# A change to a kernel

A Trainium2 kernel in raw Bass for eight cores. Each change is traced through the code before it is run; then its result is given, and at the end why.

## The inputs

From the reference program:

~~~python
kernel_name = 'mk_seq_postln_d1_jaxref_1024_0f7295'
~~~

The reference program's inputs, by name, type and shape, before any split over the cores:

~~~text
L0_attn_x: float32 [8, 4096, 1024]
L0_attn_Wq: float32 [1024, 1024]
L0_attn_bq: float32 [1024]
L0_attn_Wk: float32 [1024, 1024]
L0_attn_bk: float32 [1024]
L0_attn_Wv: float32 [1024, 1024]
L0_attn_bv: float32 [1024]
L0_attn_Wo: float32 [1024, 1024]
L0_attn_bo: float32 [1024]
L0_ffn_router_indices: int32 [2048, 2]
L0_ffn_routing_weights: float32 [2048, 8]
L0_ffn_gate_up_proj: float32 [8, 1024, 2048]
L0_ffn_gate_up_proj_bias: float32 [8, 2048]
L0_ffn_down_proj: float32 [8, 1024, 1024]
L0_ffn_down_proj_bias: float32 [8, 1024]
~~~

## The kernel

This version passes the check below. Parts that the changes do not touch are left out, as marked.

~~~python
import contextlib
import numpy as np
import ml_dtypes
import concourse.bass as bass
import concourse.mybir as mybir
from concourse.bass_utils import run_bass_kernel_spmd
F32 = mybir.dt.float32
BF16 = mybir.dt.bfloat16
I32 = mybir.dt.int32
AF = mybir.ActivationFunctionType
ALU = mybir.AluOpType
AX = mybir.AxisListType
B = 8
SEQ = 4096
D = 1024
NE = 8
NT = 2048
NQ2 = NT // B
EPS = 1e-5
NEG = -1e30
NSLOT = 10
# ... lines 22 to 30 stand in the diff
        self.slots = []
        self.begin = {}
        self.tend = {}
        self.build()
        self.number()
    def kchunk(self, s, c):
        return 4 * s + c if s < 4 else 16 + 8 * ((s - 4) // 8) + 7 - c
    def last_user(self, n):
        return n // 4 if n < 16 else 4 + n - 16
    def proj(self, n):
        if n < 16:
            out = [Unit("K", n)]
            if n % 4 == 3:
                out.append(Unit("Q2", n // 4))
        else:
            out = [Unit("K", n), Unit("Q", n)]
        return out + [Unit("V", n, 0), Unit("V", n, 1)]
    def s1_side(self, s):
        return [Unit("S1", s, p, qt, c) for p in range(2) for qt in range(2) for c in range(2 * qt + 2)]
    def s1_main(self, s):
        j = 7 - (s - 4) % 8
        return [Unit("S1", s, p, qt, c) for p in range(2) for qt in range(4) for c in range(j + 1)]
    def s1_chunk(self, s, c):
        return [Unit("S1", s, p, qt, c) for p in range(2) for qt in range(4)]
# ... lines 55 to 84 stand in the diff
        for n in range(4):
# ... lines 86 to 105 stand in the diff
        alone(self.s1_chunk(4, 1))
        alone(self.proj(24))
        alone(self.s1_chunk(4, 0) + [Unit("M", 4, 0), Unit("M", 4, 1)])
# ... lines 109 to 134 stand in the diff
            for _ in range(3):
# ... lines 136 to 156 stand in the diff
            if x.kind == "S1":
                self.maxdone[(x.a, x.b)] = x
        self.max_order = sorted(self.maxdone, key=lambda y: self.maxdone[y].u)
        self.max_count = {y: i + 1 for i, y in enumerate(self.max_order)}
def qbuf(s):
    return 3 if s >= 4 and (s - 4) % 8 == 0 else s % 3
def qturn(s):
    if qbuf(s) == 3:
        return (s - 4) // 8
    return sum(1 for x in range(s) if qbuf(x) == qbuf(s))
# ... lines 167 to 182 left out
def build_program():
    od = Order()
    nc = bass.Bass("TRN2", target_bir_lowering=False)
    es = contextlib.ExitStack()
    io = {n: nc.dram_tensor(n, shape, dt, kind="ExternalInput").ap() for n, (shape, dt) in INPUTS.items()}
# ... lines 188 to 190 left out
        return nc.dram_tensor(name, shape, dt, kind="Internal").ap()
# ... lines 192 to 196 left out
    def sb(name, shape, dt):
        return es.enter_context(nc.sbuf_tensor(name, shape, dt))
    def sem(name):
        return es.enter_context(nc.semaphore(name))
    KP = sb("KP", [128, NSLOT * 4 * 512], BF16)
    VP = sb("VP", [128, NSLOT * 4 * 384], BF16)
    QP = sb("QP", [128, 4 * 4 * 512], BF16)
    XT = [sb(f"XT{i}", [128, 4096], BF16) for i in range(2)]
    WK = [sb(f"WK{i}", [128, 2048], BF16) for i in range(2)]
    WQ = [sb(f"WQ{i}", [128, 2048], BF16) for i in range(2)]
    WV = [sb(f"WV{i}", [128, 2048], BF16) for i in range(2)]
    TAB = [sb(f"TAB{i}", [128, 1536], BF16) for i in range(2)]
# ... lines 209 to 217 stand in the diff
    XN = [sb(f"XN{i}", [128, 1024], F32) for i in range(3)]
    HB = sb("HB", [128, 4096], BF16)
    ACC = sb("ACC", [128, 2048], F32)
    FT = sb("FT", [128, 1024], BF16)
    SG = sb("SG", [128, 256], F32)
    MASKD = sb("MASKD", [128, 128], BF16)
    TRINEG = sb("TRINEG", [128, 128], BF16)
    SIDENEG = sb("SIDENEG", [128, 16], BF16)
    IDENT = sb("IDENT", [128, 128], BF16)
    MX = sb("MX", [128, 3 * 128], F32)
    MZ = sb("MZ", [128, 2 * 8 * 65], BF16)
# ... lines 229 to 235 left out
    STAT = sb("STAT", [128, 100], F32)
    EPSC = sb("EPSC", [128, 3], F32)
    XQ, H1T = HB[:, 0:2048], HB[:, 0:2048]
    BVB, INTT, CXS = HB[:, 2048:3072], HB[:, 2048:4096], HB[:, 2048:4096]
# ... lines 240 to 247 stand in the diff
    qp = QP[:, :].rearrange("p (b h c) -> p b h c", b=4, h=4)
    mx = MX[:, :].rearrange("p (b h q c) -> p b h q c", b=3, h=4, q=4)
    mz = MZ[:, :].rearrange("p (b h q z) -> p b h q z", b=2, h=2, q=4)
    mrow = mz[:, :, :, :, 64]
    VO = (0, 64, 192, 256)
    s_c, s_mk, s_bo = sem("consts"), sem("masks_side"), sem("bo_ld")
    s_zr = sem("zero_rows")
    s_xc = [sem(f"xcast{i}") for i in range(12)]
    s_xq = sem("xq_t")
    s_wk = [sem(f"wk{i}") for i in range(2)]
    s_wq = [sem(f"wq{i}") for i in range(2)]
    s_wv = [sem(f"wv{i}") for i in range(2)]
    s_wo = sem("wo_ld")
# ... lines 261 to 264 left out
    s_kp = [sem(f"kp{i}") for i in range(NSLOT)]
    s_qst = [sem(f"qst{i}") for i in range(4)]
    s_qp = [sem(f"qp{i}") for i in range(4)]
    s_cs = [[sem(f"cs{i}_{p}") for p in range(2)] for i in range(2)]
    s_cx = sem("cx_ld")
    s_xn = [sem(f"xn{i}") for i in range(3)]
    s_os = [sem(f"os{i}") for i in range(3)]
    s_fw = [sem(f"fw{i}") for i in range(4)]
    s_h1d, s_h1t = sem("h1_st"), sem("h1_t")
    s_dnb = [sem(f"dnb{i}") for i in range(2)]
    s_of = sem("of_st")
# ... lines 276 to 283 stand in the diff
    s_exp, s_eo, s_va, s_sg, s_on, s_fo = (sem("probs"), sem("eo"), sem("vals"), sem("exp_gate"), sem("out_n"),
                                           sem("ffn_n"))
    s_la, s_fa = sem("ln_exp"), sem("ffn_ln_exp")
    s_row = sem("max_row")
    s_lse = sem("ln_sum")
    s_lg = sem("ln_gate")
    s_xb, s_dt, s_dm = sem("xbias"), sem("down_bias_part"), sem("down_bias")
    def wi_of(n):
        return n // 4 if n < 16 else 4 + (n - 16) // 8
    def last_unit_of_w(wi):
        return od.find[("V", 4 * wi + 3 if wi < 4 else 16 + 8 * (wi - 4) + 7, 1, 0, 0)]
# ... lines 295 to 303 stand in the diff
            e.wait_ge(s_eo, 2 * y.rope + 2)
        elif y.kind == "V":
            e.wait_ge(s_va, 2 * y.i + 2)
        elif y.kind == "G":
            e.wait_ge(s_gu, 3 * y.i + 2)
        elif y.kind == "D":
            e.wait_ge(s_da, 2 * y.i + 2)
        elif y.kind == "O":
            e.wait_ge(s_oh, y.i + 1)
        elif y.kind == "M":
            e.wait_ge(s_row, y.i + 1)
        else:
            e.wait_ge(s_bias, 1)
    def pe_x(e, n):
        if n < 2:
            e.wait_ge(s_xs[n], 16)
        else:
# ... lines 321 to 440 stand in the diff
            return 16 * kt, 256
        return max(0, 128 * (kt - 4 * (7 - (s - 4) % 8))), 512
    def pe_scores(e, t):
        s, h, kt, first, last = od.steps[t]
        n = od.kchunk(s, kt // 4)
        c0, nq = span(s, kt)
        b = qbuf(s)
# ... lines 448 to 487 stand in the diff
    rope_at, tail_at, dev_at, scale_at, out_at = {}, {}, {}, {}, {}
    for x in od.units:
        if x.rope >= 0:
            rope_at.setdefault(x.slot + LAG, []).append(x)
        if x.kind == "G":
            tail_at.setdefault(x.slot + 4, []).append(x)
        if x.kind == "O":
# ... lines 495 to 509 stand in the diff
        e.tensor_reduce(mx[:, m, 2 * p:2 * p + 2, qt, c],
                        aux[:, :].rearrange("p (b n) -> p b n", b=2)[:, :, 0:cols],
                        axis=AX.X, op=ALU.max).then_inc(s_mx, 1)
        if od.maxdone[(s, p)] is x:
# ... lines 514 to 528 left out
    def dve_rope(e, x):
        r = x.rope
        e.wait_ge(s_eo, 2 * r + 2)
        if x.kind == "Q2":
            nq = 256
            e.wait_ge(s_tabq, 16 * (x.a + 1))
            tab = TABQ
        else:
            nq = 512
            e.wait_ge(s_tab[x.a % 2], 16 * (x.a // 2 + 1))
            tab = TAB[x.a % 2]
        st = ST[r % 2]
        if r >= 2:
            y = od.ropes[r - 2]
            if y.kind == "K":
                e.wait_ge(s_kp[y.a % NSLOT], 64 * (y.a // NSLOT + 1))
            else:
# ... lines 546 to 558 stand in the diff
        nq = 256 if s < 4 else 512
        lo, hi = (0, 64) if h % 2 == 0 else (64, 128)
        ct = CT[b // 2 % 2]
        if b >= 4:
            k = b // 2 - 2
# ... lines 564 to 573 stand in the diff
            e.wait_ge(s_int, x.i)
        e.tensor_scalar(G1, aux[:, 0:256], BGU[:, col:col + 1], 7.0, ALU.add, ALU.min).then_inc(s_gu, 1)
        e.tensor_scalar(U1, aux[:, 512:768], BGU[:, col + 8:col + 9], 7.0, ALU.add, ALU.min).then_inc(s_gu, 1)
        e.wait_ge(s_gu, 3 * x.i + 2)
        e.tensor_scalar(U1, U1, -7.0, None, ALU.max).then_inc(s_gu, 1)
    def dve_glu_tail(e, x):
        e.wait_ge(s_sg, 2 * x.i + 2)
        e.tensor_tensor(GL, SG[:, :], G1, ALU.mult).then_inc(s_gl, 1)
        e.wait_ge(s_gl, x.i + 1)
        if x.b == 0 and x.a > 0:
            e.wait_ge(s_u, od.find[("D", x.a - 1, 3, 0, 0)].u + 1)
# ... lines 585 to 591 stand in the diff
            e.wait_ge(s_cf, 5)
        elif x.i >= 4:
            e.wait_ge(s_da, 2 * x.i - 6)
        for u in range(2):
            a = ACC[:, 1024 * u + 256 * x.b:1024 * u + 256 * (x.b + 1)]
            e.scalar_tensor_tensor(a, aux[:, 512 * u:512 * u + 256], COEF[:, 16 + 8 * u + x.a:17 + 8 * u + x.a],
                                   a, ALU.mult, ALU.add).then_inc(s_da, 1)
    def dve_rows(e, src, st, chain, n):
# ... lines 600 to 602 left out
        e.bn_aggr(st[:, 12:14], st[:, 0:12].rearrange("p (a b) -> p a b", b=6)).then_inc(chain, 1)
# ... lines 604 to 606 left out
        return o if o < 2 else 2 + 2 * (o - 2)
    def dve_out(e, x):
        o = x.i
# ... lines 610 to 616 stand in the diff
        dve_rows(e, xn, STAT[:, 20 * (o % 3):20 * (o % 3) + 20], s_ln, 3 * o)
    def dve_scale(e, x):
        o = x.i
        st = STAT[:, 20 * (o % 3):20 * (o % 3) + 20]
        e.wait_ge(s_la, la0(o + 1))
        if o >= 2:
            e.tensor_tensor(st[:, 14:15], st[:, 14:15], st[:, 18:19], ALU.mult).then_inc(s_lr, 1)
# ... lines 624 to 626 left out
    def dve_coef(e):
# ... lines 628 to 634 left out
            e.tensor_scalar(c, IOTA[:, :], COEF[:, 49 + 2 * u:50 + 2 * u], None, ALU.is_equal).then_inc(s_cf, 1)
        e.wait_ge(s_cf, 3)
        e.tensor_tensor(COEF[:, 0:16], COEF[:, 0:16], COEF[:, 16:32], ALU.add).then_inc(s_cf, 1)
# ... lines 638 to 650 stand in the diff
                dve_norm(e, x)
            for x in units:
                if x.kind == "S1":
# ... lines 654 to 658 left out
                elif x.kind == "O":
                    dve_out(e, x)
# ... lines 661 to 667 stand in the diff
                dve_scale(e, x)
            if k == ffn_slot:
# ... lines 670 to 672 left out
            if k == ffn_slot + 2:
                for u in range(2):
                    st = STAT[:, 60 + 20 * u:80 + 20 * u]
                    e.wait_ge(s_fa, 2 * u + 2)
# ... lines 677 to 683 stand in the diff
            e.wait_ge(s_u, x.u + 1)
            e.activation(qp[64:65, qbuf(s), 2 * p:2 * p + 2, 0:nq],
                         aux[64:65, :].rearrange("p (h c) -> p h c", h=2)[:, :, 0:nq], AF.Copy).then_inc(s_row, 1)
        elif x.rope >= 0:
            nq = 256 if x.kind == "Q2" else 512
            g = x.a if x.kind == "Q2" else wi_of(x.a) % 4
# ... lines 690 to 696 stand in the diff
        elif x.kind == "V":
            n, half = x.a, x.b
            e.wait_ge(s_u, x.u + 1)
            if n >= NSLOT:
                e.wait_ge(s_pv, od.tend[od.last_user(n - NSLOT)])
            elif x.i == 0:
                e.wait_ge(s_one, 1)
# ... lines 704 to 707 left out
    def act_recip(e, t, part):
        s, h = od.steps[t][0:2]
        b = 4 * s + h
        nq = 256 if s < 4 else 512
# ... lines 712 to 724 stand in the diff
        n = la0(o)
        e.wait_ge(s_ln, 3 * o + 3)
        e.activation(st[:, 16:17], st[:, 13:14], AF.Ln, bias=EPSC[:, 0:1]).then_inc(s_la, 1)
        e.wait_ge(s_la, n + 1)
        if o >= 2:
            e.activation(st[:, 17:18], st[:, 16:17], AF.Exp, scale=-1.0).then_inc(s_la, 1)
        e.activation(st[:, 14:15], st[:, 16:17], AF.Exp, scale=-0.5).then_inc(s_la, 1)
# ... lines 732 to 736 left out
    def act_out(e, x):
        o = x.i
        st = STAT[:, 20 * (o % 3):20 * (o % 3) + 20]
# ... lines 740 to 744 left out
        e.activation(dst, XN[o % 3][:, :], AF.Identity, bias=st[:, 15:16], scale=st[:, 14:15]).then_inc(s_on, 1)
    def scalar_program(e):
# ... lines 747 to 749 left out
        glu = {}
        for x in od.units:
# ... lines 752 to 765 stand in the diff
                act_recip(e, x, 1)
            for part, x in glu.get(k, ()):
                if part == 0:
# ... lines 769 to 771 left out
                    e.activation(SG[:, :], G1, AF.Exp, scale=-1.702).then_inc(s_sg, 1)
# ... lines 773 to 784 left out
            if k == ffn_slot + 1:
                for u in range(2):
                    st = STAT[:, 60 + 20 * u:80 + 20 * u]
# ... lines 788 to 791 left out
            if k == ffn_slot + 3:
                for u in range(2):
                    a = ACC[:, 1024 * u:1024 * (u + 1)]
                    st = STAT[:, 60 + 20 * u:80 + 20 * u]
# ... lines 796 to 821 left out
        src = io["gu"][ex, i] if i < 8 else io["dn"][ex, i - 8]
        e.dma_start(FW[:, 2048 * (pc % 4):2048 * (pc % 4 + 1)], src).then_inc(s_fw[pc % 4], 16)
    def pool_program(e):
# ... lines 825 to 842 left out
        for wi in range(2, 8):
# ... lines 844 to 849 left out
        for pc in range(96):
# ... lines 851 to 858 left out
        for k in range(len(od.slots)):
            for what, x in todo.get(k, ()):
# ... lines 861 to 872 left out
                else:
# ... lines 874 to 879 left out
                    for ex in range(NE):
                        row = XN[ex % 2]
                        e.wait_ge(s_dnb[ex % 2], 16 * (ex // 2 + 1))
                        for u in range(2):
# ... lines 884 to 889 left out
                            e.tensor_tensor(a, XN[2][:, :], a, ALU.add).then_inc(s_dm, 1)
    def sp_x(e, n):
# ... lines 892 to 894 left out
        if n >= 2:
            e.wait_ge(s_xc[ci], 16)
            e.wait_ge(s_u, od.find[("V", n - 2, 1, 0, 0)].u + 1)
# ... lines 898 to 911 stand in the diff
                e.wait_ge(s_one, 1)
            for pr in range(2):
                for hh in range(2):
                    e.dma_start(kp[0:64, n % NSLOT, 2 * pr + hh, :],
# ... lines 916 to 922 stand in the diff
                                st[64 * hh:64 * (hh + 1), nq * pr:nq * (pr + 1)]).then_inc(s_qst[s % 4], 16)
    def sp_q(e, s):
        b = qbuf(s)
# ... lines 926 to 931 stand in the diff
        e.dma_start(qp[0:65, b, :, 0:nq], q_d[s, :, :, 0:nq].rearrange("h p c -> p h c")).then_inc(s_qp[b], 16)
    def sp_ctx(e, t):
        s, h, kt, first, last = od.steps[t]
        b = 4 * s + h
        g = s if s < 4 else (s - 4) // 8
        kk = g + 4 * (h // 2)
        e.wait_ge(s_norm, b + 1)
# ... lines 939 to 942 left out
        nq = 256 if s < 4 else 512
        e.dma_start(dst, CT[b // 2 % 2][:, 0:nq]).then_inc(s_cs[s % 2][h // 2], 16)
    def sync_program(e):
# ... lines 946 to 958 left out
        def at(k, what, x):
            todo.setdefault(max(0, k), []).append((what, x))
        for n in range(1, 48):
            at(0 if n < 2 else od.find[("V", n - 2, 1, 0, 0)].slot + 3, "x", n)
        for x in od.ropes:
# ... lines 964 to 970 left out
            elif x.kind == "Q" and x.a == 17:
                at(x.slot + LAG + 3, "q", 5)
        for s in range(6, 36):
            if qbuf(s) == 3:
# ... lines 975 to 990 stand in the diff
        at(side + 7, "h1t", 0)
        for ex in range(NE):
            at(side + 8 + 8 * ex, "dnb", ex)
        at(ffn_slot + 4, "of", 0)
        for k in range(len(od.slots) + 12):
            for what, x in todo.get(k, ()):
# ... lines 997 to 1000 left out
                elif what == "q":
                    sp_q(e, x)
# ... lines 1003 to 1009 stand in the diff
                    if o >= 5:
                        e.wait_ge(s_os[o % 3], 16 * ((o - 2) // 3))
                    elif o >= 2:
                        e.wait_ge(s_dm, 16)
                    src = io["xq"][128 * o:128 * (o + 1), :] if o < 2 else \
                        io["x"][512 * (7 - (x.a - 4) % 8) + 128 * x.b:512 * (7 - (x.a - 4) % 8) + 128 * (x.b + 1), :]
                    e.dma_start(XN[o % 3][:, :], src).then_inc(s_xn[o % 3], 16)
# ... lines 1017 to 1086 left out
    tab = np.concatenate([cs, sn, cs], axis=3).astype(bf)
# ... lines 1088 to 1161 left out
~~~

## The check

Each version is built for the chip and then run in the instruction-level simulator with its race detector on. The run must end, and the outputs must be finite and agree with the reference within bounds. A version can fail by a data race, a semaphore race, a deadlock, NaN or inf, wrong values, a read of memory that it has not written, or a refusal by the build. The simulator fills memory that was never written with NaN and refuses most reads of bytes that still belong to an earlier tile.

## Change 1, to the kernel above

~~~diff
--- before.py
+++ after.py
@@ -22,9 +22,11 @@
 LNEXP_SET = 6
 _NC_CACHE = {}
 class Unit:
+    PARTS = {"K": 4, "Q": 4, "Q2": 2, "V": 2, "B": 4, "O": 4, "G": 2, "D": 2, "S1": 1, "M": 1}
     def __init__(self, kind, a=0, b=0, c=0, d=0):
         self.kind, self.a, self.b, self.c, self.d = kind, a, b, c, d
-        self.u = self.i = self.slot = self.rope = -1
+        self.u = self.i = self.slot = self.slot0 = self.rope = self.bank = -1
+        self.prev = None
 class Order:
     def __init__(self):
         self.steps = []
@@ -55,30 +57,37 @@
     def build(self):
         def alone(units):
             for x in units:
-                self.slots.append((None, [x]))
-        def block(s, placed, nxt=None, own=True):
+                self.slots.append((None, [(x, p, Unit.PARTS[x.kind]) for p in range(Unit.PARTS[x.kind])]))
+        def block(s, longs, short, nxt=None, own=True):
             if s < 4:
-                kts = [list(range(16))] * 4
+                kts = list(range(16))
             else:
                 j = 7 - (s - 4) % 8
-                order = [4 * c + i for c in range(j - 1, -1, -1) for i in range(4)] + [4 * j + i for i in range(4)]
-                kts = [order] * 4
-            n = 4 * len(kts[0])
+                kts = [4 * c + i for c in range(j - 1, -1, -1) for i in range(4)] + [4 * j + i for i in range(4)]
+            n = 4 * len(kts)
+            longs = [x for _, x in sorted(longs, key=lambda y: y[0])]
+            parts = [(x, p, Unit.PARTS[x.kind]) for x in longs for p in range(Unit.PARTS[x.kind])]
+            lo = 0.25 if longs and longs[0].kind == "O" and s > 28 else 0.0
+            items = [(lo + (0.97 - lo) * (i + 0.5) / len(parts), 2, x) for i, x in enumerate(parts)]
+            items += [(share, 1, (x, 0, 1)) for share, x in short]
+            items.sort(key=lambda y: y[0])
             at = [[] for _ in range(n)]
-            for share, x in sorted(placed, key=lambda y: y[0]):
-                at[min(n - 1, int(share * n))].append(x)
+            total, sofar = sum(c for _, c, _ in items), 0
+            for share, c, x in items:
+                k = int((n - 1) * (sofar + 0.5 * c) / total)
+                at[max(k, min(n - 1, int(share * n)) if lo else 0)].append(x)
+                sofar += c
             if own:
-                at[3].append(Unit("M", s, 1))
+                at[3].append((Unit("M", s, 1), 0, 1))
             if nxt is not None:
-                last = max([i for i in range(n) for x in at[i] if (x.kind, x.a, x.b) == ("S1", nxt, 0)] + [0])
-                at[min(n - 2, last + 3)].append(Unit("M", nxt, 0))
+                last = max([i for i in range(n) for x, _, _ in at[i] if (x.kind, x.a, x.b) == ("S1", nxt, 0)] + [0])
+                assert last < n - 4
+                at[min(n - 4, last + 3)].append((Unit("M", nxt, 0), 0, 1))
             self.begin[s] = len(self.slots)
-            k = 0
             for h in range(4):
-                for kt in kts[h]:
-                    self.steps.append((s, h, kt, kt == kts[h][0], kt == kts[h][-1]))
-                    self.slots.append((len(self.steps) - 1, at[k]))
-                    k += 1
+                for i, kt in enumerate(kts):
+                    self.steps.append((s, h, kt, i == 0, i == len(kts) - 1))
+                    self.slots.append((len(self.steps) - 1, at[h * len(kts) + i]))
             self.tend[s] = len(self.steps)
         def even(units, lo, hi):
             return [(lo + (hi - lo) * (i + 0.5) / len(units), x) for i, x in enumerate(units)]
@@ -86,20 +95,18 @@
             alone(self.proj(n))
         alone(self.s1_side(0) + [Unit("M", 0, 0), Unit("M", 0, 1)])
         for s in range(4):
-            placed = []
+            longs, short = [], []
             if s < 3:
                 pr = [x for n in range(4 * s + 4, 4 * s + 8) for x in self.proj(n)]
-                placed += even(pr, 0, 0.7)
-                placed += even(self.s1_side(s + 1), 0.75, 1.0)
-                if s == 1:
-                    placed += [(0.5, Unit("B"))]
+                longs += even(pr + [Unit("B")] if s == 1 else pr, 0, 1)
+                short += even(self.s1_side(s + 1), 0.72, 0.95)
             else:
                 for n in range(16, 22):
                     f = (n - 16) / 6
-                    placed += even(self.proj(n), f, f + 1 / 6)
+                    longs += even(self.proj(n), f, f + 1 / 6)
                     if n > 16:
-                        placed += even(self.s1_chunk(4, 7 - (n - 17)), f, f + 1 / 6)
-            block(s, placed, s + 1 if s < 3 else None, s > 0)
+                        short += even(self.s1_chunk(4, 7 - (n - 17)), f, f + 1 / 6)
+            block(s, longs, short, s + 1 if s < 3 else None, s > 0)
         alone(self.proj(22))
         alone(self.s1_chunk(4, 2))
         alone(self.proj(23))
@@ -109,26 +116,30 @@
         pieces = [Unit("G", e, i) if i < 8 else Unit("D", e, i - 8) for e in range(NE) for i in range(12)]
         for m in range(32):
             s, g, j = 4 + m, m // 8, 7 - m % 8
-            placed = []
+            longs, short = [], []
             if m + 9 < 32:
-                placed += even(self.proj(16 + m + 9), 0, 0.6)
+                longs += even(self.proj(16 + m + 9), 0, 0.9)
             if j > 0:
-                placed += even(self.s1_main(s + 1), 0, 0.9)
+                short += even(self.s1_main(s + 1), 0, 0.9)
             if g < 3:
                 nxt = 4 + 8 * (g + 1)
                 if j == 6:
-                    placed += even(self.s1_chunk(nxt, 7) + self.s1_chunk(nxt, 6), 0.3, 0.95)
-                elif j < 6:
-                    placed += even(self.s1_chunk(nxt, j), 0.3, 0.95)
+                    short += even(self.s1_chunk(nxt, 7) + self.s1_chunk(nxt, 6), 0.3, 0.95)
+                elif 0 < j < 6:
+                    short += even(self.s1_chunk(nxt, j), 0.3, 0.95)
+                elif j == 0:
+                    short += even(self.s1_chunk(nxt, j), 0.1, 0.85)
             if m == 0:
-                placed += [(0.25, Unit("O", 3, 0)), (0.3, Unit("O", 3, 1))]
-            if 1 <= m <= 24:
-                placed += even(pieces[4 * (m - 1):4 * m], 0, 1)
+                longs += [(0.25, Unit("O", 3, 0)), (0.3, Unit("O", 3, 1))]
+            else:
+                longs += even(pieces[:j + 1], 0, 1) if pieces else []
+                pieces = pieces[j + 1:]
             if m >= 25:
-                placed += even([Unit("O", s - 1, qt) for qt in range(4)], 0.2, 1.0)
-            block(s, placed, s + 1 if m < 31 else None, m > 0)
+                longs += even([Unit("O", s - 1, qt) for qt in range(4)], 0.2, 1.0)
+            block(s, longs, short, s + 1 if m < 31 else None, m > 0)
+        assert not pieces
         self.begin[36] = len(self.slots)
-        for _ in range(6):
+        for _ in range(8):
             self.slots.append((None, []))
         for qt in range(4):
             alone([Unit("O", 35, qt)])
@@ -136,21 +147,37 @@
                 self.slots.append((None, []))
         for _ in range(6):
             self.slots.append((None, []))
+    def ahead(self, k, n):
+        t = self.slots[k][0]
+        while n > 0 and self.slot_of.get(t + 1) == k + 1:
+            t, k, n = t + 1, k + 1, n - 1
+        return t
     def number(self):
         self.units = []
         count = {}
         self.find = {}
         self.rope_at, self.late = {}, {}
         ropes = 0
-        for k, (_, units) in enumerate(self.slots):
-            for x in units:
-                x.u, x.slot = len(self.units), k
-                x.i = count.get(x.kind, 0)
-                count[x.kind] = x.i + 1
-                self.units.append(x)
-                self.find[(x.kind, x.a, x.b, x.c, x.d)] = x
-                if x.kind in ("K", "Q", "Q2"):
-                    x.rope, ropes = ropes, ropes + 1
+        self.done = [[] for _ in self.slots]
+        held, last, flip = [None, None], [None, None], 0
+        for k, (_, parts) in enumerate(self.slots):
+            for x, p, n in parts:
+                if p == 0:
+                    x.bank = 1 - flip if held[1 - flip] is None else flip
+                    assert held[x.bank] is None
+                    x.slot0, x.prev, flip = k, last[x.bank], x.bank
+                    held[x.bank] = last[x.bank] = x
+                if p == n - 1:
+                    held[x.bank] = None
+                    x.u, x.slot = len(self.units), k
+                    x.i = count.get(x.kind, 0)
+                    count[x.kind] = x.i + 1
+                    self.units.append(x)
+                    self.done[k].append(x)
+                    self.find[(x.kind, x.a, x.b, x.c, x.d)] = x
+                    if x.kind in ("K", "Q", "Q2"):
+                        x.rope, ropes = ropes, ropes + 1
+        self.slot_of = {t: k for k, (t, _) in enumerate(self.slots) if t is not None}
         self.ropes = [x for x in self.units if x.rope >= 0]
         self.maxdone = {}
         for x in self.units:
@@ -209,9 +236,10 @@
     TABQ = sb("TABQ", [128, 768], BF16)
     P = [sb(f"P{i}", [128, 512], BF16) for i in range(3)]
     EO = sb("EO", [128, 1024], BF16)
-    T = sb("T", [128, 2048], BF16)
+    T = sb("T", [128, 1024], BF16)
     ST = [sb(f"ST{i}", [128, 1024], BF16) for i in range(2)]
     CT = [sb(f"CT{i}", [128, 512], BF16) for i in range(2)]
+    CXB = sb("CXB", [128, 512], F32)
     REC = sb("REC", [128, 512], F32)
     FW = sb("FW", [128, 8192], BF16)
     BIASB = sb("BIASB", [128, 1024], F32)
@@ -240,8 +268,8 @@
     MASKS = FT[:, :]
     G1, U1, GL = FT[:, 0:256], FT[:, 256:512], FT[:, 512:768]
     WO = FW[:, :].rearrange("p (k c) -> p k c", k=8)
-    S2 = [es.enter_context(nc.psum_tensor(f"S2_{i}", [128, 512], F32)) for i in range(2)]
-    CTX = [es.enter_context(nc.psum_tensor(f"CTX{i}", [128, 512], F32)) for i in range(2)]
+    S2 = [es.enter_context(nc.psum_tensor(f"S2_{i}", [128, 512], F32)) for i in range(3)]
+    CTX = es.enter_context(nc.psum_tensor("CTX", [128, 512], F32))
     AUX = [es.enter_context(nc.psum_tensor(f"AUX{i}", [128, 1024], F32)) for i in range(2)]
     kp = KP[:, :].rearrange("p (s h c) -> p s h c", s=NSLOT, h=4)
     vp = VP[:, :].rearrange("p (s k c) -> p s k c", s=NSLOT, k=4)
@@ -276,8 +304,8 @@
     s_u, s_s2, s_pv = sem("unit"), sem("scores"), sem("ctx")
     s_one, s_bvb, s_bias = sem("ones"), sem("bvb"), sem("biasb")
     s_rope, s_mx, s_m = sem("rope"), sem("rowmax_part"), sem("rowmax")
-    s_rec, s_norm = sem("recip"), sem("norm")
-    s_zero = sem("zero_strips")
+    s_cp, s_rec, s_norm = sem("ctx_copy"), sem("recip"), sem("norm")
+    s_zero, s_qz = sem("zero_strips"), sem("zero_rows_q")
     s_oh, s_ln, s_lr = sem("resid"), sem("ln"), sem("ln_scale")
     s_gu, s_gl, s_int, s_da = sem("gate_up"), sem("glu"), sem("inter"), sem("down_acc")
     s_cf, s_fl, s_fr = sem("coef"), sem("ffn_ln"), sem("ffn_scale")
@@ -295,9 +323,9 @@
     def sname(n):
         return 4 + n - 16
     def pe_bank(e, x):
-        if x.u < 2:
+        y = x.prev
+        if y is None:
             return
-        y = od.units[x.u - 2]
         if y.kind == "S1":
             e.wait_ge(s_mx, y.i + 1)
         elif y.kind in ("K", "Q", "Q2"):
@@ -321,120 +349,112 @@
             e.wait_ge(s_xt[n % 2], 16 * (n // 2))
     def s1_cols(x):
         return 128 * (x.c + 1) if x.a >= 4 and x.d == 7 - (x.a - 4) % 8 else 512
-    def pe_unit(e, x):
-        aux = AUX[x.u % 2]
-        pe_bank(e, x)
-        if x.kind == "S1":
-            s, p, qt, c = x.a, x.b, x.c, x.d
-            n = od.kchunk(s, c)
-            e.wait_ge(s_qp[qbuf(s)], 16 * (qturn(s) + 1))
-            e.wait_ge(s_kp[n % NSLOT], 64 * (n // NSLOT + 1))
-            e.wait_ge(s_one, 1)
-            cols = s1_cols(x)
-            masked = c >= 2 * qt if s < 4 else c == 7 - (s - 4) % 8
-            if s < 4 and x.i == 0:
-                e.wait_ge(s_mk, 16)
-            for hh in range(2):
-                h = 2 * p + hh
-                i = e.matmul(aux[:, 512 * hh:512 * hh + cols],
-                             qp[0:65, qbuf(s), h, 128 * qt:128 * (qt + 1)], kp[0:65, n % NSLOT, h, 0:cols],
-                             start=True, stop=not masked)
-                if masked and s < 4:
-                    i = e.matmul(aux[:, 512 * hh:512 * (hh + 1)], IDENT[:, :],
-                                 MASKS[:, 512 * (c - 2 * qt):512 * (c - 2 * qt + 1)], start=False, stop=True)
-                elif masked:
-                    i = e.matmul(aux[:, 512 * hh + cols - 128:512 * hh + cols], IDENT[:, :], MASKD[:, :],
-                                 start=False, stop=True)
-            i.then_inc(s_u, 1)
-        elif x.kind in ("K", "Q", "Q2"):
-            if x.kind == "Q2":
-                wi, nq = x.a, 256
-                e.wait_ge(s_xq, 16)
-                src = XQ
-                e.wait_ge(s_wq[wi % 2], 16 * (wi // 2 + 1))
-                w = WQ[wi % 2]
-            else:
-                n, nq = x.a, 512
-                wi = wi_of(n)
-                pe_x(e, n)
-                src = XT[n % 2][:, :]
-                if x.kind == "K":
-                    e.wait_ge(s_wk[wi % 2], 16 * (wi // 2 + 1))
-                    w = WK[wi % 2]
-                else:
-                    e.wait_ge(s_wq[wi % 2], 16 * (wi // 2 + 1))
-                    w = WQ[wi % 2]
-            for half in range(2):
-                for k in range(8):
-                    i = e.matmul(aux[:, 512 * half:512 * half + nq],
-                                 w[:, 256 * k + 128 * half:256 * k + 128 * (half + 1)],
-                                 src[:, nq * k:nq * (k + 1)], start=(k == 0), stop=(k == 7))
-            i.then_inc(s_u, 1)
-        elif x.kind == "V":
-            n, half = x.a, x.b
-            wi = wi_of(n)
-            pe_x(e, n)
-            e.wait_ge(s_wv[wi % 2], 16 * (wi // 2 + 1))
-            for kk in range(2):
-                t0 = 128 * (2 * half + kk)
-                for k in range(8):
-                    i = e.matmul(aux[:, 512 * kk:512 * kk + 256],
-                                 XT[n % 2][:, 512 * k + t0:512 * k + t0 + 128],
-                                 WV[wi % 2][:, 256 * k:256 * (k + 1)], start=(k == 0), stop=(k == 7))
-            i.then_inc(s_u, 1)
-        elif x.kind == "M":
-            s, p = x.a, x.b
-            e.wait_ge(s_m, od.max_count[(s, p)])
-            e.wait_ge(s_zero, 1)
-            for hh in range(2):
-                for qt in range(2 if s < 4 else 4):
-                    i = e.matmul(aux[0:65, 512 * hh + 128 * qt:512 * hh + 128 * (qt + 1)],
-                                 mz[:, od.max_count[(s, p)] % 2, hh, qt, :], IDENT[:, :], start=True, stop=True)
-            i.then_inc(s_u, 1)
+    def pe_maxima(e, x):
+        s, p, qt, c = x.a, x.b, x.c, x.d
+        aux = AUX[x.bank]
+        n = od.kchunk(s, c)
+        e.wait_ge(s_qp[qbuf(s)], 16 * (qturn(s) + 1))
+        e.wait_ge(s_kp[n % NSLOT], 64 * (n // NSLOT + 1))
+        e.wait_ge(s_one, 1)
+        cols = s1_cols(x)
+        masked = c >= 2 * qt if s < 4 else c == 7 - (s - 4) % 8
+        if s < 4 and x.i == 0:
+            e.wait_ge(s_mk, 16)
+        for hh in range(2):
+            h = 2 * p + hh
+            i = e.matmul(aux[:, 512 * hh:512 * hh + cols],
+                         qp[:, qbuf(s), h, 128 * qt:128 * (qt + 1)], kp[:, n % NSLOT, h, 0:cols],
+                         start=True, stop=not masked)
+            if masked and s < 4:
+                i = e.matmul(aux[:, 512 * hh:512 * (hh + 1)], IDENT[:, :],
+                             MASKS[:, 512 * (c - 2 * qt):512 * (c - 2 * qt + 1)], start=False, stop=True)
+            elif masked:
+                i = e.matmul(aux[:, 512 * hh + cols - 128:512 * hh + cols], IDENT[:, :], MASKD[:, :],
+                             start=False, stop=True)
+        i.then_inc(s_u, 1)
+    def pe_turn(e, x):
+        s, p = x.a, x.b
+        e.wait_ge(s_m, od.max_count[(s, p)])
+        e.wait_ge(s_zero, 1)
+        for hh in range(2):
+            for qt in range(2 if s < 4 else 4):
+                i = e.matmul(AUX[x.bank][0:65, 512 * hh + 128 * qt:512 * hh + 128 * (qt + 1)],
+                             mz[:, od.max_count[(s, p)] % 2, hh, qt, :], IDENT[:, :], start=True, stop=True)
+        i.then_inc(s_u, 1)
+    def pe_waits(e, x):
+        if x.kind == "Q2":
+            e.wait_ge(s_xq, 16)
+            e.wait_ge(s_wq[x.a % 2], 16 * (x.a // 2 + 1))
+        elif x.kind in ("K", "Q", "V"):
+            wi = wi_of(x.a)
+            pe_x(e, x.a)
+            w = s_wk if x.kind == "K" else s_wq if x.kind == "Q" else s_wv
+            e.wait_ge(w[wi % 2], 16 * (wi // 2 + 1))
         elif x.kind == "B":
             e.wait_ge(s_bvb, 1)
             e.wait_ge(s_wo, 16)
-            for half in range(2):
-                for k in range(8):
-                    i = e.matmul(aux[:, 512 * half:512 * (half + 1)], BVB[:, 128 * k:128 * (k + 1)],
-                                 WO[:, k, 512 * half:512 * (half + 1)], start=(k == 0), stop=(k == 7))
-            i.then_inc(s_u, 1)
+        elif x.kind == "O" and x.a < 4:
+            e.wait_ge(s_cx, 16)
+            e.wait_ge(s_wo, 16)
         elif x.kind == "O":
-            s, qt = x.a, x.b
-            if s < 4:
-                e.wait_ge(s_cx, 16)
-                cx = CXS.rearrange("p (k c) -> p k c", k=8)
-                e.wait_ge(s_wo, 16)
-            else:
-                e.wait_ge(s_cx, 16 * (s - 28 + 2))
-                cx = HB[:, :].rearrange("p (k c) -> p k c", k=8)
-                e.wait_ge(s_wo, 32)
-            for half in range(2):
-                for k in range(8):
-                    i = e.matmul(aux[:, 512 * half:512 * (half + 1)], cx[:, k, 128 * qt:128 * (qt + 1)],
-                                 WO[:, k, 512 * half:512 * (half + 1)], start=(k == 0), stop=(k == 7))
-            i.then_inc(s_u, 1)
+            e.wait_ge(s_cx, 16 * (x.a - 28 + 2))
+            e.wait_ge(s_wo, 32)
         elif x.kind == "G":
             pc = 12 * x.a + x.b
             e.wait_ge(s_fw[pc % 4], 16 * (pc // 4 + 1))
             e.wait_ge(s_h1t, 128)
-            w = FW[:, 2048 * (pc % 4):2048 * (pc % 4 + 1)]
-            for half in range(2):
-                for k in range(8):
-                    i = e.matmul(aux[:, 512 * half:512 * half + 256],
-                                 w[:, 256 * k + 128 * half:256 * k + 128 * (half + 1)],
-                                 H1T[:, 256 * k:256 * (k + 1)], start=(k == 0), stop=(k == 7))
-            i.then_inc(s_u, 1)
         else:
             pc = 12 * x.a + 8 + x.b
             e.wait_ge(s_fw[pc % 4], 16 * (pc // 4 + 1))
             e.wait_ge(s_int, 8 * (x.a + 1))
-            w = FW[:, 2048 * (pc % 4):2048 * (pc % 4 + 1)]
-            for u in range(2):
-                for k in range(8):
-                    i = e.matmul(aux[:, 512 * u:512 * u + 256],
-                                 INTT[:, 256 * k + 128 * u:256 * k + 128 * (u + 1)],
+    def pe_unit(e, x, part, parts):
+        aux = AUX[x.bank]
+        if part == 0:
+            pe_bank(e, x)
+        if x.kind == "S1":
+            pe_maxima(e, x)
+            return
+        if x.kind == "M":
+            pe_turn(e, x)
+            return
+        if part == 0:
+            pe_waits(e, x)
+        for half in range(2):
+            for k in range(8):
+                if (8 * half + k) * parts // 16 != part:
+                    continue
+                if x.kind in ("K", "Q", "Q2"):
+                    wi, nq = (x.a, 256) if x.kind == "Q2" else (wi_of(x.a), 512)
+                    src = XQ if x.kind == "Q2" else XT[x.a % 2][:, :]
+                    w = WK[wi % 2] if x.kind == "K" else WQ[wi % 2]
+                    i = e.matmul(aux[:, 512 * half:512 * half + nq],
+                                 w[:, 256 * k + 128 * half:256 * k + 128 * (half + 1)],
+                                 src[:, nq * k:nq * (k + 1)], start=(k == 0), stop=(k == 7))
+                elif x.kind == "V":
+                    t0 = 128 * (2 * x.b + half)
+                    i = e.matmul(aux[:, 512 * half:512 * half + 256],
+                                 XT[x.a % 2][:, 512 * k + t0:512 * k + t0 + 128],
+                                 WV[wi_of(x.a) % 2][:, 256 * k:256 * (k + 1)], start=(k == 0), stop=(k == 7))
+                elif x.kind == "B":
+                    i = e.matmul(aux[:, 512 * half:512 * (half + 1)], BVB[:, 128 * k:128 * (k + 1)],
+                                 WO[:, k, 512 * half:512 * (half + 1)], start=(k == 0), stop=(k == 7))
+                elif x.kind == "O":
+                    cx = (CXS if x.a < 4 else HB[:, :]).rearrange("p (k c) -> p k c", k=8)
+                    i = e.matmul(aux[:, 512 * half:512 * (half + 1)], cx[:, k, 128 * x.b:128 * (x.b + 1)],
+                                 WO[:, k, 512 * half:512 * (half + 1)], start=(k == 0), stop=(k == 7))
+                elif x.kind == "G":
+                    pc = 12 * x.a + x.b
+                    w = FW[:, 2048 * (pc % 4):2048 * (pc % 4 + 1)]
+                    i = e.matmul(aux[:, 512 * half:512 * half + 256],
+                                 w[:, 256 * k + 128 * half:256 * k + 128 * (half + 1)],
+                                 H1T[:, 256 * k:256 * (k + 1)], start=(k == 0), stop=(k == 7))
+                else:
+                    pc = 12 * x.a + 8 + x.b
+                    w = FW[:, 2048 * (pc % 4):2048 * (pc % 4 + 1)]
+                    i = e.matmul(aux[:, 512 * half:512 * half + 256],
+                                 INTT[:, 256 * k + 128 * half:256 * k + 128 * (half + 1)],
                                  w[:, 256 * k:256 * (k + 1)], start=(k == 0), stop=(k == 7))
+        if part == parts - 1:
             i.then_inc(s_u, 1)
     def span(s, kt):
         if s < 4:
@@ -448,40 +468,37 @@
         if first:
             e.wait_ge(s_row, od.find[("M", s, h // 2, 0, 0)].i + 1)
         e.wait_ge(s_kp[n % NSLOT], 64 * (n // NSLOT + 1))
-        if t >= 2:
-            e.wait_ge(s_exp, t - 1)
+        if t >= 3:
+            e.wait_ge(s_exp, t - 2)
         diag = s < 4 or kt >= 4 * (7 - (s - 4) % 8)
-        i = e.matmul(S2[t % 2][:, c0:nq], kp[0:65, n % NSLOT, h, 128 * (kt % 4):128 * (kt % 4 + 1)],
-                     qp[0:65, b, h, c0:nq], start=True, stop=not diag)
+        i = e.matmul(S2[t % 3][:, c0:nq], kp[:, n % NSLOT, h, 128 * (kt % 4):128 * (kt % 4 + 1)],
+                     qp[:, b, h, c0:nq], start=True, stop=not diag)
         if diag and s < 4:
-            i = e.matmul(S2[t % 2][:, c0:c0 + 16], IDENT[:, :], SIDENEG[:, :], start=False, stop=True)
+            i = e.matmul(S2[t % 3][:, c0:c0 + 16], IDENT[:, :], SIDENEG[:, :], start=False, stop=True)
         elif diag:
-            i = e.matmul(S2[t % 2][:, c0:c0 + 128], IDENT[:, :], TRINEG[:, :], start=False, stop=True)
+            i = e.matmul(S2[t % 3][:, c0:c0 + 128], IDENT[:, :], TRINEG[:, :], start=False, stop=True)
         i.then_inc(s_s2, 1)
     def pe_ctx(e, t):
         s, h, kt, first, last = od.steps[t]
         n = od.kchunk(s, kt // 4)
         c0, nq = span(s, kt)
         b = 4 * s + h
-        if first and b >= 2:
-            e.wait_ge(s_norm, b - 1)
+        if first and b >= 1:
+            e.wait_ge(s_cp, b)
         e.wait_ge(s_va, 2 * (2 * n + kt % 4 // 2) + 2)
         e.wait_ge(s_exp, t + 1)
-        e.matmul(CTX[b % 2][:, c0:nq], vp[:, n % NSLOT, kt % 4, VO[h]:VO[h] + 128],
+        e.matmul(CTX[:, c0:nq], vp[:, n % NSLOT, kt % 4, VO[h]:VO[h] + 128],
                  P[t % 3][:, c0:nq], start=first, stop=last).then_inc(s_pv, 1)
     def tensor_program(e):
         e.wait_ge(s_c, 16 * 12)
         ahead = 0
-        for k, (t, units) in enumerate(od.slots):
+        for k, (t, parts) in enumerate(od.slots):
             if t is not None:
-                while ahead <= t:
+                while ahead <= od.ahead(k, 2):
                     pe_scores(e, ahead)
                     ahead += 1
-                if k + 1 < len(od.slots) and od.slots[k + 1][0] is not None:
-                    pe_scores(e, ahead)
-                    ahead += 1
-            for x in units:
-                pe_unit(e, x)
+            for x, part, n in parts:
+                pe_unit(e, x, part, n)
             if t is not None:
                 pe_ctx(e, t)
     LAG = 2
@@ -495,15 +512,16 @@
             dev_at.setdefault(x.slot + 1, []).append(x)
             scale_at.setdefault(x.slot + 2, []).append(x)
             out_at.setdefault(x.slot + 3, []).append(x)
-    norm_at = {}
+    norm_at, copy_at = {}, {}
     for k, (t, _) in enumerate(od.slots):
         if t is not None and od.steps[t][4]:
-            norm_at[k + 3] = [t]
+            copy_at[k + 1] = t
+            norm_at[k + 4] = [t]
     last_d = od.units[max(x.u for x in od.units if x.kind == "D")]
     ffn_slot = last_d.slot + LAG
     def dve_max(e, x):
         s, p, qt, c = x.a, x.b, x.c, x.d
-        aux = AUX[x.u % 2]
+        aux = AUX[x.bank]
         e.wait_ge(s_u, x.u + 1)
         m = mbuf(s)
         cols = s1_cols(x)
@@ -546,13 +564,23 @@
                 s = y.a if y.kind == "Q2" else sname(y.a)
                 e.wait_ge(s_qst[s % 4], 64 * (s // 4 + 1))
         if r > 0:
-            e.wait_ge(s_rope, 3 * r)
-        e.tensor_tensor(T[:, 0:2 * nq], EO[:, 0:2 * nq], tab[:, 0:2 * nq], ALU.mult).then_inc(s_rope, 1)
-        e.tensor_tensor(T[:, 2 * nq:4 * nq], EO[:, 0:2 * nq], tab[:, nq:3 * nq], ALU.mult).then_inc(s_rope, 1)
-        e.wait_ge(s_rope, 3 * r + 2)
-        t4 = T[:, 0:4 * nq].rearrange("p (a b c) -> p a b c", a=2, b=2)
-        e.tensor_tensor(st[:, 0:2 * nq].rearrange("p (a c) -> p a c", a=2), t4[:, :, 0, :], t4[:, :, 1, :],
-                        ALU.subtract).then_inc(s_rope, 1)
+            e.wait_ge(s_rope, 4 * r)
+        t2 = T[:, 0:2 * nq]
+        e.tensor_tensor(t2, EO[:, 0:2 * nq], tab[:, 0:2 * nq], ALU.mult).then_inc(s_rope, 1)
+        e.wait_ge(s_rope, 4 * r + 1)
+        e.tensor_tensor(st[:, 0:nq], t2[:, 0:nq], t2[:, nq:2 * nq], ALU.subtract).then_inc(s_rope, 1)
+        e.wait_ge(s_rope, 4 * r + 2)
+        e.tensor_tensor(t2, EO[:, 0:2 * nq], tab[:, nq:3 * nq], ALU.mult).then_inc(s_rope, 1)
+        e.wait_ge(s_rope, 4 * r + 3)
+        e.tensor_tensor(st[:, nq:2 * nq], t2[:, 0:nq], t2[:, nq:2 * nq], ALU.subtract).then_inc(s_rope, 1)
+    def dve_copy(e, t):
+        s, h, kt, first, last = od.steps[t]
+        b = 4 * s + h
+        nq = 256 if s < 4 else 512
+        e.wait_ge(s_pv, t + 1)
+        if b >= 1:
+            e.wait_ge(s_norm, b)
+        e.tensor_copy(CXB[:, 0:nq], CTX[:, 0:nq]).then_inc(s_cp, 1)
     def dve_norm(e, t):
         s, h, kt, first, last = od.steps[t]
         b = 4 * s + h
@@ -564,10 +592,10 @@
             sk = k // 2
             e.wait_ge(s_cs[sk % 2][k % 2], 16 * (sk // 2 + 1))
         e.wait_ge(s_rec, b + 1)
-        e.tensor_tensor(ct[lo:hi, 0:nq], CTX[b % 2][lo:hi, 0:nq], REC[lo:hi, 0:nq],
+        e.tensor_tensor(ct[lo:hi, 0:nq], CXB[lo:hi, 0:nq], REC[lo:hi, 0:nq],
                         ALU.mult).then_inc(s_norm, 1)
     def dve_glu(e, x):
-        aux = AUX[x.u % 2]
+        aux = AUX[x.bank]
         e.wait_ge(s_u, x.u + 1)
         col = 16 * x.a + x.b
         if x.i > 0:
@@ -585,7 +613,7 @@
         e.scalar_tensor_tensor(INTT[:, 256 * x.b:256 * (x.b + 1)], U1, 1.0, GL,
                                ALU.add, ALU.mult).then_inc(s_int, 1)
     def dve_down(e, x):
-        aux = AUX[x.u % 2]
+        aux = AUX[x.bank]
         e.wait_ge(s_u, x.u + 1)
         if x.i == 0:
             e.wait_ge(s_dm, 16)
@@ -610,7 +638,7 @@
         xn = XN[o % 3]
         e.wait_ge(s_u, x.u + 1)
         e.wait_ge(s_xb, o + 1)
-        e.tensor_tensor(xn[:, :], AUX[x.u % 2][:, :], xn[:, :], ALU.add).then_inc(s_oh, 1)
+        e.tensor_tensor(xn[:, :], AUX[x.bank][:, :], xn[:, :], ALU.add).then_inc(s_oh, 1)
         e.wait_ge(s_oh, o + 1)
         if o >= 3:
             e.wait_ge(s_on, o - 2)
@@ -638,13 +666,16 @@
         e.wait_ge(s_cf, 4)
         e.tensor_tensor(COEF[:, 16:32], COEF[:, 0:16], RW[:, :], ALU.mult).then_inc(s_cf, 1)
     def vector_program(e):
-        e.memset(KP[64:65, :], -1.0)
+        e.memset(QP[64:128, :], 0.0).then_inc(s_qz, 1)
+        e.memset(KP[64:128, :], -1.0)
         e.memset(VP[:, :].rearrange("p (k x) -> p k x", x=192)[:, :, 64:128], 1.0).then_inc(s_one, 1)
         e.memset(mz[:, :, :, :, 0:64], 0.0).then_inc(s_zero, 1)
         dve_coef(e)
         e.tensor_copy(BVB.rearrange("p (k c) -> p k c", k=8),
                       BV[:, :].unsqueeze(2).to_broadcast([128, 8, 128])).then_inc(s_bvb, 1)
-        for k, (t, units) in enumerate(od.slots):
+        for k, units in enumerate(od.done):
+            if k in copy_at:
+                dve_copy(e, copy_at[k])
             for x in tail_at.get(k, ()):
                 dve_glu_tail(e, x)
             for x in norm_at.get(k, ()):
@@ -661,7 +692,7 @@
                 elif x.kind == "B":
                     e.wait_ge(s_u, x.u + 1)
                     e.wait_ge(s_bo, 16)
-                    e.tensor_tensor(BIASB[:, :], AUX[x.u % 2][:, :], BIASB[:, :], ALU.add).then_inc(s_bias, 1)
+                    e.tensor_tensor(BIASB[:, :], AUX[x.bank][:, :], BIASB[:, :], ALU.add).then_inc(s_bias, 1)
             for x in rope_at.get(k, ()):
                 dve_rope(e, x)
             for x in scale_at.get(k, ()):
@@ -677,7 +708,7 @@
                     e.scalar_tensor_tensor(st[:, 15:16], st[:, 12:13], -1.0, st[:, 14:15],
                                            ALU.mult, ALU.mult).then_inc(s_fr, 1)
     def act_unit(e, x):
-        aux = AUX[x.u % 2]
+        aux = AUX[x.bank]
         if x.kind == "M":
             s, p = x.a, x.b
             nq = 256 if s < 4 else 512
@@ -690,7 +721,7 @@
             col = (0 if x.kind == "K" else 8) + 2 * g
             e.wait_ge(s_u, x.u + 1)
             if x.rope > 0:
-                e.wait_ge(s_rope, 3 * x.rope - 1)
+                e.wait_ge(s_rope, 4 * x.rope - 1)
             for half in range(2):
                 e.activation(EO[:, nq * half:nq * (half + 1)], aux[:, 512 * half:512 * half + nq], AF.Identity,
                              bias=BKQ[:, col + half:col + half + 1]).then_inc(s_eo, 1)
@@ -712,13 +743,20 @@
         lo, hi = (0, 64) if h % 2 == 0 else (64, 128)
         sl, sh = (64, 128) if h % 2 == 0 else (0, 64)
         if part == 0:
-            e.wait_ge(s_pv, t + 1)
+            e.wait_ge(s_cp, b + 1)
             if b >= 2:
                 e.wait_ge(s_norm, b - 1)
-            e.activation(REC[lo:hi, 0:nq], CTX[b % 2][sl:sh, 0:nq], AF.Ln).then_inc(s_lse, 1)
+            e.activation(REC[lo:hi, 0:nq], CXB[sl:sh, 0:nq], AF.Ln).then_inc(s_lse, 1)
         else:
             e.wait_ge(s_lse, b + 1)
             e.activation(REC[lo:hi, 0:nq], REC[lo:hi, 0:nq], AF.Exp, scale=-1.0).then_inc(s_rec, 1)
+    def act_exp(e, t):
+        s, h, kt, first, last = od.steps[t]
+        c0, nq = span(s, kt)
+        e.wait_ge(s_s2, t + 1)
+        if t >= 3:
+            e.wait_ge(s_pv, t - 2)
+        e.activation(P[t % 3][:, c0:nq], S2[t % 3][:, c0:nq], AF.Exp, scale=0.125).then_inc(s_exp, 1)
     def act_dev(e, x):
         o = x.i
         st = STAT[:, 20 * (o % 3):20 * (o % 3) + 20]
@@ -752,14 +790,12 @@
             if x.kind == "G":
                 for i in range(3):
                     glu.setdefault(x.slot + 1 + i, []).append((i, x))
-        for k, (t, units) in enumerate(od.slots):
-            if t is not None:
-                s, h, kt, first, last = od.steps[t]
-                c0, nq = span(s, kt)
-                e.wait_ge(s_s2, t + 1)
-                if t >= 3:
-                    e.wait_ge(s_pv, t - 2)
-                e.activation(P[t % 3][:, c0:nq], S2[t % 2][:, c0:nq], AF.Exp, scale=0.125).then_inc(s_exp, 1)
+        ahead = 0
+        for k, units in enumerate(od.done):
+            if od.slots[k][0] is not None:
+                while ahead <= od.ahead(k, 1):
+                    act_exp(e, ahead)
+                    ahead += 1
             for x in norm_at.get(k + 2, ()):
                 act_recip(e, x, 0)
             for x in norm_at.get(k + 1, ()):
@@ -898,14 +934,14 @@
             e.dma_start(XT[n % 2][:, :], xbf_d[ci]).then_inc(s_xt[n % 2], 16)
         if n >= 2:
             y = od.find[("K", n - 2, 0, 0, 0)] if n - 2 < 16 else od.find[("Q", n - 2, 0, 0, 0)]
-            e.wait_ge(s_rope, 3 * y.rope + 2)
+            e.wait_ge(s_rope, 4 * y.rope + 3)
         e.dma_start(TAB[n % 2][:, :], io["tab"][g, pos]).then_inc(s_tab[n % 2], 16)
     def sp_rope(e, x):
         r = x.rope
         st = ST[r % 2]
         if x.kind == "K":
             n = x.a
-            e.wait_ge(s_rope, 3 * r + 3)
+            e.wait_ge(s_rope, 4 * r + 4)
             if n >= NSLOT:
                 e.wait_ge(s_pv, od.tend[od.last_user(n - NSLOT)])
             else:
@@ -916,7 +952,7 @@
                                 st[64 * hh:64 * (hh + 1), 512 * pr:512 * (pr + 1)]).then_inc(s_kp[n % NSLOT], 16)
         else:
             s, nq = (x.a, 256) if x.kind == "Q2" else (sname(x.a), 512)
-            e.wait_ge(s_rope, 3 * r + 3)
+            e.wait_ge(s_rope, 4 * r + 4)
             for pr in range(2):
                 for hh in range(2):
                     e.dma_start(q_d[s, 2 * pr + hh, 0:64, 0:nq],
@@ -926,6 +962,7 @@
         nq = 256 if s < 4 else 512
         e.wait_ge(s_qst[s % 4], 64 * (s // 4 + 1))
         e.wait_ge(s_zr, 16)
+        e.wait_ge(s_qz, 1)
         old = [y for y in range(s) if qbuf(y) == b]
         if old:
             e.wait_ge(s_pv, od.tend[old[-1]])
@@ -975,16 +1012,16 @@
                 at(od.begin[s - 7] + 1, "q", s)
             else:
                 at(od.begin[s - 1] + 1, "q", s)
-        for k, (t, units) in enumerate(od.slots):
+        for k, (t, _) in enumerate(od.slots):
             if t is not None and od.steps[t][4] and od.steps[t][1] % 2 == 1:
-                at(k + 4, "ctx", t)
+                at(k + 5, "ctx", t)
         for x in od.units:
             if x.kind == "O":
                 at(xn_slot(x), "xn", x)
                 if x.a < 4 and x.b == 0:
-                    at(x.slot - 10, "cxs", x)
+                    at(x.slot0 - 12, "cxs", x)
                 elif x.b == 0:
-                    at(max(x.slot - 4, od.begin[x.a + 1] + 4), "cx", x)
+                    at(od.begin[x.a + 1] + 6, "cx", x)
                 if x.a >= 4:
                     at(x.slot + 4, "st", x)
         side = od.find[("O", 3, 1, 0, 0)].slot
@@ -1003,7 +1040,7 @@
                 elif what == "ctx":
                     sp_ctx(e, x)
                 elif what == "tabq":
-                    e.wait_ge(s_rope, 3 * od.find[("Q2", x - 1, 0, 0, 0)].rope + 2)
+                    e.wait_ge(s_rope, 4 * od.find[("Q2", x - 1, 0, 0, 0)].rope + 3)
                     e.dma_start(TABQ[:, :], io["tabq"][x]).then_inc(s_tabq, 16)
                 elif what == "xn":
                     o = x.i
~~~

### Trace

1. Hunks in order.
- Unit/Order: `PARTS`, `slot0`, `bank`, `prev`. Long units are cut into 2 or 4 parts; `block` spreads parts and short units by share.
- Placement: the side blocks 0 to 2 get new share ranges, and block 3 and the 32 main blocks are respaced too; 8 empty slots start the tail.
- `ahead`, and `number`: `u` is given at the last part; AUX bank comes from `held`/`flip`.
- Memory: T halved to 1024, CXB added, S2 three banks, CTX one bank, semaphores `s_cp` and `s_qz`.
- PE: `pe_bank` uses `x.prev`; units are split; scores run two steps ahead; contraction is 128 rows.
- DVE: `dve_copy`, four-step rope, norm from CXB, memsets of QP and KP rows 64 to 127.
- ACT: recip from CXB, `act_exp` one step ahead.
- SP: rope counts times 4, `s_qz` in `sp_q`, later ctx slots and changed cx slots.

2. PSUM space. S2 takes 3 banks, CTX 1, AUX 2 x 2 = 4, which makes 8. In SBUF, T loses 2048 bytes per partition and CXB adds 2048, so the total is unchanged.

3. 128-row contraction: who writes rows 65 to 127? `e.memset(QP[64:128, :], 0.0)` and `e.memset(KP[64:128, :], -1.0)`. The products there are 0 * -1 = 0, so only row 64 counts, as before. `sp_q` waits `s_qz` before it loads rows 0 to 64, and maxima wait `s_one` and `s_qp`. Finite and ordered.

4. S2 and P rings. Scores t waits `s_exp` >= t-2, so exp t-3 has read S2[t%3]. Exp t waits `s_pv` >= t-2, so context t-3 has read P[t%3]. ACT at slot k needs scores t+1; PE issued these by slot k-1. Closed.

5. Single CTX bank. Head b's first context waits `s_cp` >= b, the copy of head b-1. Copy b waits `s_pv` and `s_norm` >= b, so CXB was read by norm b-1, which itself followed `s_rec` and therefore the Ln read. REC keeps its `b >= 2` wait. Closed.

6. Rope. Product, subtract, product, subtract wait at 4r+1, 4r+2, 4r+3. T is rewritten only after the first subtract. EO is released at 4(r-1)+3 = `4 * x.rope - 1`, TAB at 4r+3, and the stores wait 4r+4. All counts agree.

7. AUX banks and `u`. Longs run one at a time and shorts are one part, so one bank is always free for a short and `held` asserts hold. `x.prev` is the last unit in the same bank. `s_u` rises at the last part, in `u` order.

8. FFN pieces: can D(e,0) come so soon after G(e,7) that PE stalls before the DVE tail at slot+4? The pieces per block are 7,6,5,4,3,2,1,8,... so the crossing 7 to 8 falls in m=2 (n=96): shares 0.083 and 0.25 with K at 0.1125 between. Crossing 19 to 20 is in m=4, 0.375 and 0.625, with V at 0.5625 between. Crossing 31 to 32 is in m=8, where V ties D at 0.5625 and precedes it, since projections are listed first. At least two other parts lie between in each, several slots. Closed.

9. Side blocks: does each maximum follow the projection it reads? Take s=0, n=64. `pr` is proj(4) to proj(7): K and two V for n=4,5,6 give 4+2+2 = 8 parts each, and n=7 gives K 4, Q2 2, V 4 = 10. That is 34 parts. `longs` shares from `even(pr, 0, 1)` serve only for sorting; the placed share is `0.97 * (i + 0.5) / 34`. K7 holds parts 24 to 27 and Q2(1) (7 // 4 = 1) parts 28 and 29, at shares 0.813 and 0.842.
The shorts are `even(self.s1_side(s + 1), 0.72, 0.95)`: 12 units, the first at 0.72 + 0.23 * 0.5 / 12 = 0.7296, then 0.749, 0.768. Part 25 stands at 0.7275 and part 26 at 0.756, so the first S1(1,...) sorts between them, ahead of Q2(1).

10. Does slot placement restore the order? `items.sort` fixes the sequence; `sofar` grows monotonically, so k never decreases, and `at[k].append` keeps the order within a slot (`lo` is 0 here). PE therefore issues S1(1,0,0,0) before either part of Q2(1). The old code put projections in 0 to 0.7 and maxima from 0.75, so that order is gone.

11. What does that S1 wait for? `e.wait_ge(s_qp[qbuf(s)], 16 * (qturn(s) + 1))`: qbuf(1) = 1, qturn(1) = 0, so `s_qp[1]` >= 16. The incrementer is the DMA in `sp_q`, for s=1 first on buffer 1. It first waits `s_qst[1]` >= 64, the four stores of 16 in `sp_rope` for Q2(1). Those wait `s_rope` >= 4r+4, whose DVE ops wait `s_eo`, which ACT raises only after `s_u` reaches Q2(1)'s `u+1`. That increment is on Q2(1)'s last matmul, queued on PE behind the waiting S1. Is any other Q2(1) created? proj(7) is the only printed source, and only block 0 places it. The ring closes: S1 -> s_qp -> s_qst -> rope -> s_eo -> Q2 -> PE queue. The Trainium skill's PSUM page says matmuls start and complete in program order, so Q2 cannot overtake.

12. The same in s=1: 38 parts with B sorted last. Q2(2) stays at parts 28 and 29, with shares 0.727 and 0.753, while the first S1 is at 0.7296, between the two parts. Q2's second part carries `s_u`, so block 1 has the ring too. In s=2, 34 parts again give the order of s=0.

13. Other places. In block 3, Q2 is absent; Q16 ends near slot 5 and the first S1(4,...) comes near slot 9, which leaves room. In block 35, O(34,0) starts at slot 4 while its context store needs the norm of slot 3, which PE has already fed. No earlier failure appears: the first phase ends with `alone` units in order, and the assert `last < n - 4` holds, with p=0 maxima ending at share 0.825.

14. Weighing: buffers, counts and banks agree, but block 0 puts a maxima unit ahead of the projection whose output it waits for. This holds on every schedule and comes early, before any output. The forecast is a deadlock.

Verdict before the run: it deadlocks (chance of passing: 4 in 100).

### Result

The version deadlocked.

~~~text
DeadlockException: Deadlock detected!
simulate(): machine quiescent with 5 timeline(s) still parked — deadlock:
  Core 0: SP waits for DVE, DVE waits for PE, PE waits for SP.
  Core 0: SP is stuck at I-47121 (EventSemaphore, just before kernel.py:951): rope (Sem175) is 32 and must be >= 36. DVE I-31060 (TensorTensor, kernel.py:569) would add 1, but comes 14 instructions after I-31046, where DVE is stuck; 303 more instructions would add to it.
  Core 0: DVE is stuck at I-31046 (EventSemaphore, just before kernel.py:528): unit (Sem169) is 36 and must be >= 37. PE I-885 (Matmult, kernel.py:369) would add 1, but comes 6 instructions after I-879, where PE is stuck; 1546 more instructions would add to it.
  Core 0: PE is stuck at I-879 (EventSemaphore, just before kernel.py:365): qp1 (Sem146) is 0 and must be >= 16. SP I-47137 (DMACopy, kernel.py:969) would add 16, but comes 16 instructions after I-47121, where SP is stuck; 9 more instructions would add to it.
  Core 0: PL is stuck at I-46638 (EventSemaphore, just before kernel.py:862): ctx (Sem171) is 41 and must be >= 49. PE I-888 (Matmult, kernel.py:490) would add 1, but comes 9 instructions after I-879, where PE is stuck; 2518 more instructions would add to it.
  Core 0: ACT is stuck at I-36766 (EventSemaphore, just before kernel.py:759): scores (Sem170) is 44 and must be >= 45. PE I-892 (Matmult, kernel.py:477) would add 1, but comes 13 instructions after I-879, where PE is stuck; 2515 more instructions would add to it.
~~~

## Trying a fix

Steps 9 to 11 found it; step 12 has blocks 1 and 2. Unit 36 is S1(1,0,0,0), after K7's second part; SP's "rope" 36 is K7's store, ahead of the DMA that raises `qp1`. All side maxima must follow the projections, as before, with no extra waits.

~~~diff
--- before.py
+++ after.py
@@ -100,5 +100,5 @@
                 pr = [x for n in range(4 * s + 4, 4 * s + 8) for x in self.proj(n)]
                 longs += even(pr + [Unit("B")] if s == 1 else pr, 0, 1)
-                short += even(self.s1_side(s + 1), 0.72, 0.95)
+                short += even(self.s1_side(s + 1), 0.97, 1)
             else:
                 for n in range(16, 22):
~~~

Long shares stay below 0.97, so every maximum sorts last. In blocks 0 and 2 Q2 ends at slot 46 and maxima start at 53; in block 1, 42 and 54. The last p=0 maxima fall in slots 57 and 58, below the asserted 60, with M at 60. The p=1 maxima end by 62, before their M in the next block's slot 3. The main risk is a later fault in left-out SP or Pool scheduling that this early ring hid. Chance of passing: 82 in 100.

The patched version passed the check.

The pass confirms the new order in blocks 0 to 2; the patched version was not run on a chip. The patch cures the fault without an added wait. "All side maxima must follow the projections" is too strong: a maximum needs its K chunks and Q2(s + 1), while B and the V units of the block's last two chunks need not precede it. Given up is the overlap of side maxima with projection parts inside those blocks. No other printed place needs the same change.

## Why change 1 failed

The deciding rule is code order on in-order queues: a wait on PE holds every matmul behind it, the producer's included. The Trainium skill's TensorE page states that matmuls stay in program order. Before the change, side projections took shares 0 to 0.7 and maxima 0.75 to 1.0, which kept the producer ahead. A chip would hang too: the waits are unsatisfiable, which the skill's hang page names as a cause.

The trace in hindsight. Steps 9 to 11 decided it: the share arithmetic, then the ring from S1 through `s_qp` back to PE. Step 4's "by slot k-1" does not hold at the first slot of a run that follows an `alone` slot: there PE issues scores t to t+2 in slot k itself, ahead of that slot's units, so its conclusion stands.

The trace closed the ring through Q2(1). The run parks one link earlier, at the store of K7 (rope index 8), since S1 also splits K7. Q2(1), index 9, would need a rope count of 40 and sits behind it.

Step 12's faults in blocks 1 and 2 were never reached by the failing run; for block 1 the shares 0.7275, 0.7530 and 0.7296 recount. The patched version lacks them: in block 1, Q2(2) ends at share 0.97 * 29.5 / 38 = 0.753, before the first maximum at 0.97 + 0.03 * 0.5 / 12 = 0.97125. Step 13's remark on block 3 rests partly on left-out load slots; the patch leaves that block as it was, and it passed.

To carry over. When a change respaces work by shares, recompute the queue position of each consumer against the last part of the unit it depends on, including the path back through DMA. A consumer issued first on the same in-order engine blocks its own producer.
